# A change to a kernel

A Trainium2 kernel in raw Bass. Each change is traced through the code before it is run; then its result is given, and at the end why.

## The inputs

From the reference program:

~~~python
kernel_name = 'mk_seq_preln_d1_jaxref_r4_7b5705'
_drawn_inputs = setup_inputs
def setup_inputs(seed: int=0):
    np.random.seed(seed)
    _w = jnp.asarray
    def _L0_attn_setup():
        import jax, jax.numpy as jnp
        import numpy as np
        D_MODEL = 512
        N_HEADS = 32
        N_KV_HEADS = 8
        D_K = D_MODEL // N_HEADS
        REPS = N_HEADS // N_KV_HEADS
        B, S = (2, 512)
        key = jax.random.key(seed)
        ks = jax.random.split(key, 6)
        sd = 1.0 / np.sqrt(D_MODEL)
        return {'x': jax.random.normal(ks[0], (B, S, D_MODEL), jnp.float32), 'Wq': jax.random.normal(ks[1], (D_MODEL, N_HEADS * D_K), jnp.float32) * sd, 'bq': jnp.zeros((N_HEADS * D_K,), jnp.float32), 'Wk': jax.random.normal(ks[2], (D_MODEL, N_KV_HEADS * D_K), jnp.float32) * sd, 'bk': jnp.zeros((N_KV_HEADS * D_K,), jnp.float32), 'Wv': jax.random.normal(ks[3], (D_MODEL, N_KV_HEADS * D_K), jnp.float32) * sd, 'bv': jnp.zeros((N_KV_HEADS * D_K,), jnp.float32), 'Wo': jax.random.normal(ks[4], (N_HEADS * D_K, D_MODEL), jnp.float32) * sd, 'bo': jnp.zeros((D_MODEL,), jnp.float32)}
    _L0_attn_in = _L0_attn_setup()
    def _L0_ffn_setup():
        import jax, jax.numpy as jnp
        import numpy as np
        NUM_EXPERTS_PER_TOK = 2
        key = jax.random.key(seed)
        k1, k2, k3, k4 = jax.random.split(key, 4)
        B, S, D, O, E = (4, 512, 512, 512, 8)
        x = jax.random.normal(k1, (B, S, D), dtype=jnp.float32)
        gate_w = jax.random.normal(k2, (E, D), dtype=jnp.float32) * (1.0 / np.sqrt(D))
        expert_w = jax.random.normal(k3, (E, O, D), dtype=jnp.float32) * (1.0 / np.sqrt(D))
        expert_b = jax.random.normal(k4, (E, O), dtype=jnp.float32) * 0.01
        return {'x': x, 'gate_w': gate_w, 'expert_w': expert_w, 'expert_b': expert_b}
    _L0_ffn_in = _L0_ffn_setup()
    _d = {'L0_attn_x': _L0_attn_in['x'], 'L0_attn_Wq': _L0_attn_in['Wq'], 'L0_attn_bq': _L0_attn_in['bq'], 'L0_attn_Wk': _L0_attn_in['Wk'], 'L0_attn_bk': _L0_attn_in['bk'], 'L0_attn_Wv': _L0_attn_in['Wv'], 'L0_attn_bv': _L0_attn_in['bv'], 'L0_attn_Wo': _L0_attn_in['Wo'], 'L0_attn_bo': _L0_attn_in['bo'], 'L0_ffn_gate_w': _L0_ffn_in['gate_w'], 'L0_ffn_expert_w': _L0_ffn_in['expert_w'], 'L0_ffn_expert_b': _L0_ffn_in['expert_b']}
    _x0 = _d['L0_attn_x']
    _d['L0_attn_x'] = jax.random.normal(jax.random.fold_in(jax.random.key(seed), 1), (1, 2048, 512), dtype=_x0.dtype)
    del _x0
    return _d
def setup_inputs(seed=0):
    import zlib
    import numpy as np
    out = dict(_drawn_inputs(seed))
    spreads = {'L0_attn_bq': (0.0, 0.312),
     'L0_attn_bk': (0.0, 0.8),
     'L0_attn_bv': (0.0, 0.1),
     'L0_attn_bo': (0.0, 0.1)}
    factors = {'L0_ffn_expert_b': 8.0}
    for name, (base, spread) in spreads.items():
        noise = np.random.default_rng([zlib.crc32(name.encode()), seed]).standard_normal(out[name].shape)
        drawn = base * np.exp(spread * noise) if base else spread * noise
        out[name] = jnp.asarray(drawn.astype(out[name].dtype))
    for name, factor in factors.items():
        out[name] = (out[name] * factor).astype(out[name].dtype)
    return out
~~~

## The kernel

This version passes the check below. Parts that the changes do not touch are left out, as marked.

~~~python
from contextlib import ExitStack
import concourse.bass as bass
from concourse import mybir
ALU = mybir.AluOpType
ACT = mybir.ActivationFunctionType
AX = mybir.AxisListType
F32 = mybir.dt.float32
BF16 = mybir.dt.bfloat16
U32 = mybir.dt.uint32
F32R = mybir.dt.float32r
P = 128
EPS = 1e-5
def preln_attention_moe(nc, x, Wq, bq, Wk, bk, Wv, bv, Wo, bo, gate_w, expert_w, expert_b, out):
    _, T, D = x.shape
    E = gate_w.shape[1]
    KVD = Wk.shape[1]
    DK = 16
    G = KVD // DK
    REP = D // KVD
    KD = D // P
    CH = 512
    NC = T // CH
    TT = CH // P
    NKT = T // P
    NKC = T // CH
    N = G * NC
    SCALE = DK ** -0.5
    ONE = 2 * DK
    THIRD = ONE + 2
    ROWS = THIRD + DK
    HALVES = (0, 64)
    NQD = NKD = 3 * len(HALVES)
    PROJ = [(0, 0)] + [(0, u) for u in range(1, 5)] + [(c, 0) for c in range(1, NC)]
    EARLY = len(PROJ)
    PROJ += [(c, u) for c in range(1, NC) for u in range(1, 5)]
    PROJ_BANK = [u if p < EARLY else [0, 1, 6, 7][u - 1] for p, (c, u) in enumerate(PROJ)]
    SLOTS = 4
    KSLOTS = 4
    SPLIT, MAX_T = 9, 10
    PRING = 16
    UNITS = NKT * REP
    SBANKS = [0, 1, 7]
    RING = [("score", u) for u in range(UNITS)]
    RING.insert(REP * 2 + 3, ("outputs", 0))
    RING.insert(REP * MAX_T + 4, ("maxima", 0))
    assert len(RING) % len(SBANKS) == 0
    MUNITS = REP * TT * NKC // 2
    AHEAD = MUNITS - 2 * SPLIT
    def maximum_of(i, kt):
        return (i + 1, AHEAD + 2 * kt) if kt < SPLIT else (i + 2, 2 * (kt - SPLIT))
    NS = 2 * T // P + E - 1
    SR = 4
    slots_x = nc.dram_tensor("slots_x", [NS * P, D], F32).ap()
    slots_y = nc.dram_tensor("slots_y", [NS * P, D], F32).ap()
    q_parts = nc.dram_tensor("q_parts", [2, D, T], F32).ap()
    k_parts = nc.dram_tensor("k_parts", [2, KVD, T], F32).ap()
    heads_out = nc.dram_tensor("heads_out", [NC, P, TT, G + 1, REP * DK], F32).ap()
    x_t = x.rearrange("a (n p) d -> p (a n) d", p=P)
    out_t = out.rearrange("a (n p) d -> p (a n) d", p=P)
    with ExitStack() as ctx:
        def sb(name, shape, dt=F32):
            return ctx.enter_context(nc.sbuf_tensor(name, shape, dt))
        def sem(name):
            return ctx.enter_context(nc.semaphore(name))
        bank = ctx.enter_context(nc.psum_tensor("bank", [P, 8, CH], F32))
        v_cur = sb("v_cur", [P, NKT, 2 * DK])
        wg_sb = sb("wg_sb", [P, KD, E])
        be_sb = sb("be_sb", [P, D])
        ident = sb("ident", [P, P])
        bq_sb = sb("bq_sb", [P, KD])
        bk_sb = sb("bk_sb", [P, 1])
        bo_sb = sb("bo_sb", [P, D])
        ones = sb("ones", [P, P])
        before = sb("before", [P, P])
        before_tile = sb("before_tile", [P, NKT + 1, E])
        upto = sb("upto", [P, E, E])
        rev = sb("rev", [P, NKT, E])
        steps128 = sb("steps128", [P, E, NKT])
        slot_no = sb("slot_no", [1, NS, E])
        stats = sb("stats", [P, TT, 6])
        mv = sb("mv", [P, TT, 2])
        std = sb("std", [P, TT])
        rstd = sb("rstd", [P, TT])
        mv2 = sb("mv2", [P, NKT, 2])
        std2 = sb("std2", [P, NKT])
        rstd2 = sb("rstd2", [P, NKT])
        eps_sb = sb("eps_sb", [P, 1])
# ... lines 88 to 90 left out
        shift = sb("shift", [REP * TT, 2, P], F32R)
        o_acc = sb("o_acc", [P, CH])
        o_rec = sb("o_rec", [P, TT, REP, 1])
        o_norm = sb("o_norm", [P, TT, REP, DK])
        gates = sb("gates", [P, NKT, E])
        g_w = sb("g_w", [P, 2, NKT, 1])
# ... lines 97 to 100 left out
        def in_turn(*turns):
            made = []
            for turn in turns:
                with ExitStack() as stack:
                    made.append([stack.enter_context(nc.sbuf_tensor(name, shape, dt)) for name, shape, dt in turn])
            return made
        (xT, parts, qf), = in_turn(
            [("xT", [P, NC, KD, CH], F32), ("parts", [P, 5, 2, CH], F32R), ("qf", [P, 5, CH], F32)])
        with nc.sbuf_tensor("we_raw", [P, E, KD, D], F32) as we_raw:
            pass
# ... lines 111 to 133 left out
        ys = sb("ys", [P, SR, D])
        (x_all,), (q_st, k_st, arena_p, v_all) = in_turn(
            [("x_all", [P, NKT, D], F32)],
            [("q_st", [P, SLOTS, REP, CH], F32R),
             ("k_st", [P, KSLOTS, T], F32R),
             ("arena_p", [P, 8192], F32),
             ("v_all", [P, NKT, KVD], F32)])
        x2_all = sb("x2_all", [P, NKT, D])
        EA = 4
        (_, xg, xgT, lgT, _, atT_hi, atT_lo, at), (we_hi, x2T_hi, x2T_lo) = in_turn(
            [("we_hi_early", [P, EA, KD, D], F32R),
             ("xg", [P, 2, D], F32), ("xgT", [P, 2, KD, P], F32),
             ("lgT", [E, CH], F32),
             ("spare", [P, 3 * D], F32),
             ("atT_hi", [P, 2, KD, P], F32R), ("atT_lo", [P, 2, KD, P], F32R),
# ... lines 149 to 167 left out
        std_ready = sem("std_ready")
        xn_ready = sem("xn_ready")
        t_full = sem("t_full")
        t_evac = sem("t_evac")
# ... lines 172 to 175 left out
        hi_ready = sem("hi_ready")
        parts_ready = sem("parts_ready")
        parts_stored = sem("parts_stored")
        step_n = sem("step_n")
        k0_dma = sem("k0_dma")
        kr_dma = sem("kr_dma")
        q_dma = sem("q_dma")
        s_full = sem("s_full")
        p_ready = sem("p_ready")
# ... lines 185 to 190 left out
        neg_ready = sem("neg_ready")
        ones_ready = sem("ones_ready")
        step_m = sem("step_m")
        shift_dma = sem("shift_dma")
# ... lines 195 to 225 left out
        gd_ready = sem("gd_ready")
        ge_ready = sem("ge_ready")
        chosen_ready = sem("chosen_ready")
        tot_full = sem("tot_full")
        tot_ready = sem("tot_ready")
        rank_full = sem("rank_full")
        slots_ready = sem("slots_ready")
        expert_ready = sem("expert_ready")
        zero_dma = sem("zero_dma")
        sc_dma = [sem(f"sc_dma{b}") for b in range(SR)]
        gw_ready = sem("gw_ready")
        gT_full = sem("gT_full")
        gT_evac = sem("gT_evac")
        bias_full = sem("bias_full")
        bias_done = sem("bias_done")
        xs_dma = [sem(f"xs_dma{b}") for b in range(SR)]
        y_full = sem("y_full")
        y_evac = sem("y_evac")
        ys_dma = [sem(f"ys_dma{b}") for b in range(SR)]
        yt_dma = [sem(f"yt_dma{b}") for b in range(SR)]
        sum1 = sem("sum1")
        sum2 = sem("sum2")
        out_dma = sem("out_dma")
        sp_passed = sem("sp_passed")
        dve_passed = sem("dve_passed")
        def ring_bank(entry):
            return SBANKS[RING.index(entry) % len(SBANKS)]
        B_OUT, B_MAX = ring_bank(("outputs", 0)), ring_bank(("maxima", 0))
        block = ctx.enter_context(nc.Block())
        @block.gpsimd
        def _(pool):
            pool.memset(ident[:, :], 0.0).then_inc(pool_step, 1)
            pool.wait_ge(pool_step, 1)
            pool.affine_select(out=ident[:, :], in_=ident[:, :], compare_op=ALU.not_equal, fill=1.0,
                               base=0, pattern=[[-1, P]], channel_multiplier=1).then_inc(ident_ready, 1)
            pool.memset(ones[:, :], 1.0).then_inc(pool_step, 1)
            pool.memset(before[:, :], 1.0).then_inc(pool_step, 1)
            pool.memset(upto[:, :, :], 1.0).then_inc(pool_step, 1)
            pool.wait_ge(pool_step, 4)
            pool.affine_select(out=before[:, :], in_=before[:, :], compare_op=ALU.is_gt, fill=0.0,
                               base=0, pattern=[[1, P]], channel_multiplier=-1).then_inc(pool_step, 1)
            pool.affine_select(out=upto[:, :, :], in_=upto[:, :, :], compare_op=ALU.is_ge, fill=0.0,
                               base=0, pattern=[[1, E], [-1, E]], channel_multiplier=0).then_inc(pool_step, 1)
            pool.iota(rev[:, :, :], [[0, NKT], [-1, E]], base=E, channel_multiplier=0,
                      allow_small_or_imprecise_dtypes=True).then_inc(pool_step, 1)
            pool.iota(steps128[:, :, :], [[0, E], [P, NKT]], base=0, channel_multiplier=0,
                      allow_small_or_imprecise_dtypes=True).then_inc(pool_step, 1)
            pool.iota(slot_no[:, :, :], [[1, NS], [0, E]], base=0, channel_multiplier=0,
                      allow_small_or_imprecise_dtypes=True).then_inc(pool_step, 1)
            pool.wait_ge(eye_ready, 1)
            pool.affine_select(out=before_tile[:, :, :], in_=before_tile[:, :, :], compare_op=ALU.is_gt, fill=0.0,
                               base=0, pattern=[[E, NKT + 1], [0, E]], channel_multiplier=-1).then_inc(pool_step, 1)
            pool.dma_start(wo_raw[:, :, :], Wo.rearrange("(k p) n -> p k n", p=P)).then_inc(wo_dma, 16)
            pool.wait_ge(pool_step, 10)
            pool.wait_ge(ident_ready, 1)
            pool.memset(k_st[ONE:THIRD, :, :].bitcast(F32), 1.0).then_inc(ones_ready, 1)
            pool.memset(k_st[64 + ONE:64 + THIRD, :, :].bitcast(F32), 0.0).then_inc(ones_ready, 1)
            pool.wait_ge(ones_ready, 2)
            def place_values(g):
                pool.tensor_copy(v_cur[:, :, 0:DK], v_all[:, :, bass.ds(g * DK, DK)]).then_inc(v_ready, 1)
            for p, (c, u) in enumerate(PROJ):
                if p == EARLY:
                    pool.wait_ge(xn_ready, NKT)
                    pool.wait_ge(parts_ready, p)
                    pool.memset(q_st[64 + ONE:64 + THIRD, :, :, :].bitcast(F32), 0.0).then_inc(ones_ready, 1)
                    pool.wait_ge(ones_ready, 3)
                if p == EARLY + 4:
                    pool.wait_ge(parts_ready, p)
                    pool.wait_ge(v_evac, NC)
                    place_values(0)
                    pool.wait_ge(v_ready, 1)
                pool.wait_ge(hi_ready, p + 1)
                pool.tensor_tensor(parts[:, u, 1, :], qf[:, u, :], parts[:, u, 0, :].bitcast(F32),
                                   ALU.subtract).then_inc(parts_ready, 1)
            pool.wait_ge(parts_stored, 16 * len(PROJ))
            pool.wait_ge(consts, 4)
            for z in range(NS):
                pool.dma_start(slots_x[z * P:(z + 1) * P, :], be_sb[:, :]).then_inc(zero_dma, 16)
                pool.wait_ge(zero_dma, 16 * (z + 1))
            pool.dma_start(be_sb[0:E, :], expert_b).then_inc(wc_dma, 16)
            pool.dma_start(bo_sb[:, :], bo.partition_broadcast(P)).then_inc(wc_dma, 16)
            pool.dma_start(wg_sb[:, :, :], gate_w.rearrange("(k p) n -> p k n", p=P)).then_inc(wc_dma, 16)
            pool.wait_ge(proj_full, len(PROJ))
            def load_expert(e):
                pool.dma_start(we_raw[:, bass.ds(e, 1), :, :].squeeze(1),
                               expert_w[bass.ds(e, 1)].squeeze(0).rearrange("(k p) n -> p k n", p=P)).then_inc(wc_dma, 16)
            load_expert(0)
            assert E == G
            with pool.Fori(1, G) as g:
                pool.wait_ge(pv_done, PRING // REP + NKT * NC * g)
                place_values(g)
                load_expert(g)
            pool.wait_ge(wc_dma, 16 * (3 + E))
            pool.wait_ge(s_full, UNITS * N)
            for c in range(NC):
                pool.dma_start(x2_all[:, c * TT:(c + 1) * TT, :], x_t[:, c * TT:(c + 1) * TT, :]).then_inc(xr_dma, 16)
                pool.wait_ge(xr_dma, 16 * (c + 1))
                for t in range(TT):
                    tile = x2_all[:, c * TT + t, :]
                    pool.tensor_tensor(tile, tile, bo_sb[:, :], ALU.add).then_inc(xb_ready, 1)
            pool.wait_ge(slots_ready, 1)
            for n in range(NKT):
                pool.wait_ge(xn2_ready, n + 1)
                for a in range(2):
                    pool.indirect_dma_start(slots_x, bass.IndirectOffsetOnAxis(ap=slot_i[:, a, n:n + 1], axis=0),
                                            xn2[:, n % SR, :], None).then_inc(sc_dma[n % SR], 16)
            for b in range(SR):
                pool.wait_ge(ys_dma[b], 16 * (len(range(b, NS, SR)) + 1))
            pool.wait_ge(xt_evac, 2 + NS)
            for n in range(NKT):
                pool.wait_ge(sum2, n + 1)
                for a, buf in enumerate((xs, ys)):
                    pool.indirect_dma_start(buf[:, n % SR, :], None, slots_y,
                                            bass.IndirectOffsetOnAxis(ap=slot_i[:, a, n:n + 1],
                                                                      axis=0)).then_inc(yt_dma[n % SR], 16)
        @block.sync
        def _(sp):
            for t in range(TT):
                sp.dma_start(x_all[:, t, :], x_t[:, t, :]).then_inc(x0_dma[t], 16)
            for t in range(TT):
                sp.wait_ge(x0_dma[t], 16)
                sp.sem_inc(x_ready, 1)
            sp.wait_ge(wa_dma, 16 * 9)
            for c in range(1, NC):
                sp.dma_start(x_all[:, c * TT:(c + 1) * TT, :], x_t[:, c * TT:(c + 1) * TT, :]).then_inc(x_dma[c], 16)
            for c in range(1, NC):
                sp.wait_ge(x_dma[c], 16)
                sp.sem_inc(x_ready, 1)
            def wait_first(s, value):
                sp.wait_ge(s, value)
                sp.sem_inc(sp_passed, 1)
            def store_parts(p):
                c, u = PROJ[p]
                sp.wait_ge(parts_ready, p + 1)
                dst = k_parts if u == 0 else q_parts[:, (u - 1) * P:u * P, :]
                sp.dma_start(dst[:, :, c * CH:(c + 1) * CH].rearrange("a p s -> p a s"),
                             parts[:, u, :, :].bitcast(F32)).then_inc(parts_stored, 16)
            def load_keys(g, done):
                src = [k_parts[a].rearrange("(g d) s -> g d s", d=DK)[g] for a in range(2)]
                for r in HALVES:
                    for row, a in ((0, 0), (DK, 0), (THIRD, 1)):
                        sp.dma_start(k_st[r + row:r + row + DK, g % KSLOTS, :].bitcast(F32), src[a]).then_inc(done, 16)
            def load_queries(j):
                g, qc, slot = j // NC, j % NC, j % SLOTS
                src = [q_parts[a].rearrange("(f d) s -> d f s", d=DK)[:, g * REP:(g + 1) * REP, qc * CH:(qc + 1) * CH]
                       for a in range(2)]
                for r in HALVES:
                    for a in range(2):
                        sp.dma_start(q_st[r + a * DK:r + (a + 1) * DK, slot, :, :].bitcast(F32), src[a]).then_inc(q_dma, 16)
                    sp.dma_start(q_st[r + THIRD:r + ROWS, slot, :, :].bitcast(F32), src[0]).then_inc(q_dma, 16)
                sp.wait_ge(q_dma, 16 * NQD * (j + 1))
            def place_shift(j):
                sp.wait_ge(neg_ready, 1 + j + 1)
                for a in range(2):
                    dst = q_st[ONE + a:ONE + a + 1, j % SLOTS, :, :].bitcast(F32)
                    sp.dma_start(dst.rearrange("o h (t q) -> o (h t) q", t=TT),
                                 shift[:, a, :].bitcast(F32)).then_inc(shift_dma, 16)
                sp.wait_ge(shift_dma, 1 + 32 * (j + 1))
            def store_heads(i):
                wait_first(onorm_ready, 1 + i + 1)
                slot = i + NC - 1
                dst = heads_out[bass.ds(slot % NC, 1)].squeeze(0)
                sp.dma_start(dst[:, :, bass.ds(slot // NC, 1), :].squeeze(2),
                             o_norm[:, :, :, :].rearrange("p t h d -> p t (h d)")).then_inc(o_dma, 16)
            for p in range(EARLY):
                store_parts(p)
            sp.wait_ge(parts_stored, 16 * EARLY)
            load_keys(0, k0_dma)
            load_queries(0)
            for c in range(1, NC):
                for p in range(EARLY + 4 * (c - 1), EARLY + 4 * c):
                    store_parts(p)
                if c == NC - 2:
                    place_shift(0)
                sp.wait_ge(parts_stored, 16 * (EARLY + 4 * c))
                load_queries(c)
            for g in range(1, KSLOTS):
                load_keys(g, kr_dma)
            for i in range(N - 2):
                store_heads(i)
                place_shift(i + 1)
                if i + SLOTS < N:
                    sp.wait_ge(s_full, UNITS * (i + 1))
                    if i % NC == NC - 1 and i // NC + KSLOTS < G:
                        load_keys(i // NC + KSLOTS, kr_dma)
                        sp.wait_ge(kr_dma, 16 * NKD * (i // NC + KSLOTS))
                    load_queries(i + SLOTS)
            def load_heads(c):
                src = heads_out[bass.ds(c, 1)].squeeze(0)
                sp.dma_start(at[:, bass.ds((c + 1) % 2, 1), :, :].squeeze(1),
                             src[:, :, 1:G + 1, :].rearrange("p t g f -> p t (g f)")).then_inc(at_dma, 16)
            sp.wait_ge(o_dma, 1 + 16 * (N - 2))
            sp.wait_ge(v_ready, G)
            load_heads(0)
            store_heads(N - 2)
            place_shift(N - 1)
            store_heads(N - 1)
            sp.wait_ge(o_dma, 1 + 16 * N)
            sp.wait_ge(at_dma, 16)
            sp.wait_ge(pv_done, PRING // REP + NKT * N)
            load_heads(1)
            store_heads(N)
            sp.wait_ge(o_dma, 1 + 16 * (N + 1))
            with sp.Fori(2, NC) as c:
                wait_first(at_full, TT * (c - 1))
                wait_first(at_dma, 16 * c)
                load_heads(c)
            def load_slots(s, b):
                sp.dma_start(xs[:, b, :], slots_x[bass.ds(s * P, P), :]).then_inc(xs_dma[b], 16)
            def store_slots(s, b):
                wait_first(y_evac, SR + s + 1)
                sp.dma_start(slots_y[bass.ds(s * P, P), :], ys[:, b, :]).then_inc(ys_dma[b], 16)
# ... lines 438 to 456 left out
        def _(act):
# ... lines 458 to 468 left out
            def deviation(c):
                act.wait_ge(mv_ready, c + 1)
                act.activation(std[:, :], mv[:, :, 1], ACT.Sqrt, bias=eps_sb[:, 0:1]).then_inc(std_ready, 1)
            def evacuate_transposes(c):
                for t in range(TT):
                    act.wait_ge(t_full, c * TT + t + 1)
                    act.activation(xT[:, c, :, t * P:(t + 1) * P],
                                   bank[:, 6 + t % 2, :].rearrange("p (k s) -> p k s", k=KD),
                                   ACT.Copy).then_inc(t_evac, 1)
            def evacuate_projection(p):
                u = PROJ[p][1]
                act.wait_ge(proj_full, p + 1)
                bias = bk_sb[:, 0:1] if u == 0 else bq_sb[:, u - 1:u]
                act.activation(qf[:, u, :], bank[:, PROJ_BANK[p], :], ACT.Identity, bias=bias).then_inc(proj_evac, 1)
                act.wait_ge(proj_evac, p + 1)
                act.activation(parts[:, u, 0, :], qf[:, u, :], ACT.Copy).then_inc(hi_ready, 1)
# ... lines 485 to 491 left out
            for c in range(1, NC):
# ... lines 493 to 496 left out
                evacuate_projection(4 + c)
            for p in range(EARLY, len(PROJ)):
                if PROJ[p][1] == 1:
                    act.wait_ge(parts_stored, 16 * p)
                evacuate_projection(p)
                if p == EARLY + 3:
                    act.wait_ge(wo_dma, 16)
                    act.activation(wo_hi[:, :, :], wo_raw[:, :, :], ACT.Copy).then_inc(wo_split, 1)
                    act.activation(table_warm[:, 1:2], eps_sb[:, :], ACT.Exp)
            def copy_outputs(i):
                act.wait_ge(pv_done, PRING // REP + NKT * i)
                act.activation(o_acc[:, :], bank[:, 6, :], ACT.Copy).then_inc(o_ready, 1)
# ... lines 509 to 517 left out
            copy_outputs(N)
            def hi(dst, src):
                return act.activation(dst, src, ACT.Copy)
            def expert_hi(e):
                hi(we_hi[:, bass.ds(e, 1), :, :].squeeze(1), we_raw[:, bass.ds(e, 1), :, :].squeeze(1)).then_inc(we_split, 1)
            def attention_hi(n, t):
                act.wait_ge(at_full, n + 1)
                hi(atT_hi[:, t % 2, :, :], bank[:, 2 + t % 2, :].rearrange("p (k s) -> p k s", k=KD)).then_inc(at_hi, 1)
            def gate_evac(g, t):
                act.wait_ge(gt_full, g + 1)
                act.activation(xgT[:, t % 2, :, :], bank[:, t % 2, :].rearrange("p (k s) -> p k s", k=KD),
                               ACT.Copy).then_inc(gt_evac, 1)
            def logits_evac(k):
                act.wait_ge(lg_full, k + 1)
                act.activation(lgT[:, :], bank[0:E, 6, :], ACT.Copy).then_inc(lgT_ready, 1)
# ... lines 533 to 559 left out
            def transposed_hi(q, b):
                act.wait_ge(xt_full, q + 1)
                hi(x2T_hi[:, b, :, :], bank[:, 5 + b, :].rearrange("p (k s) -> p k s", k=KD)).then_inc(xt_hi, 1)
            def output_evac(s, b):
                act.wait_ge(y_full, s + 1)
                act.wait_ge(ys_dma[b], 16 * (s // SR) + 16)
                act.activation(ys[:, b, :], bank[:, b, :], ACT.Copy).then_inc(y_evac, 1)
# ... lines 567 to 571 left out
                for b in range(2):
                    act.wait_ge(gT_full, 2 * m + b + 1)
                    act.activation(g_padT[:, b, :], bank[:, 7, b * P:(b + 1) * P], ACT.Copy).then_inc(gT_evac, 1)
            def slot_step(s, b):
                if not (isinstance(s, int) and s == NS - 1):
                    transposed_hi(s + 1, (b + 1) % 2)
                output_evac(s, b)
            transposed_hi(0, 0)
            with act.Fori(0, NS // SR) as m:
                for b in range(SR):
                    slot_step(m * SR + b, b)
            for s in range(NS // SR * SR, NS):
                slot_step(s, s % SR)
        @block.tensor
        def _(pe):
            pe.wait_ge(ident_ready, 1)
            pe.wait_ge(consts, 4)
            def transpose_chunk(c):
                for t in range(TT):
                    pe.wait_ge(xn_ready, c * TT + t + 1)
                    pe.wait_ge(t_evac, c * TT + t + 1)
                    for k in range(KD):
                        mm = pe.transpose(bank[:, 6 + t % 2, k * P:(k + 1) * P], xn[:, t, k * P:(k + 1) * P], ident[:, :])
                    mm.then_inc(t_full, 1)
            def projection_step(p, k):
                c, u = PROJ[p]
                before_p = [q for q in range(p) if PROJ_BANK[q] == PROJ_BANK[p]]
                if k == 0 and before_p:
                    pe.wait_ge(proj_evac, before_p[-1] + 1)
                w = wk_sb[:, k, :] if u == 0 else wq_sb[:, k, (u - 1) * P:u * P]
                mm = pe.matmul(bank[:, PROJ_BANK[p], :], w, xT[:, c, k, :], start=(k == 0), stop=(k == KD - 1))
                if k == KD - 1:
                    mm.then_inc(proj_full, 1)
            for c in range(NC):
                transpose_chunk(c)
                if c == 0:
                    pe.wait_ge(wa_dma, 16 * 9)
                pe.wait_ge(t_evac, 2 + TT * (c + 1))
                for k in range(KD):
                    projection_step(0 if c == 0 else 4 + c, k)
                if c > 0:
                    pe.wait_ge(v_evac, c)
                for t in range(TT):
                    for k in range(KD):
                        mm = pe.matmul(bank[:, 5, t * KVD:(t + 1) * KVD], xT[:, c, k, t * P:(t + 1) * P],
                                       wv_sb[:, k, :], start=(k == 0), stop=(k == KD - 1))
                mm.then_inc(v_full, 1)
                if c == 0:
                    for p in range(1, 5):
                        for k in range(KD):
                            projection_step(p, k)
            def max_half(j, m, q):
                h, qt, half = m // (2 * TT), m // 2 % TT, m % 2
                if q == 0:
                    pe.wait_ge(m_done, MUNITS * j + m + 1)
                return pe.matmul(bank[:, 2 + 2 * (m % 2) + q, :], q_st[64:64 + ROWS, j % SLOTS, h, qt * P:(qt + 1) * P],
                                 k_st[64:64 + ROWS, j // NC % KSLOTS, (2 * half + q) * CH:(2 * half + q + 1) * CH],
                                 start=True, stop=True)
            def max_unit(j, m):
                max_half(j, m, 0)
                max_half(j, m, 1).then_inc(m_full, 1)
            def max_transpose(j):
                pe.wait_ge(maxq_ready, j + 1)
                pe.transpose(bank[0:REP * TT, B_MAX, 0:P], max_q[:, :], ident[:, :]).then_inc(mT_full, 1)
            def ring_bank_free(i, entry):
                r = RING.index(entry) - len(SBANKS)
                kind, u = RING[r]
                if r < 0:
                    pe.wait_ge(p_ready, UNITS * i + u - UNITS + len(SBANKS) + 1)
                elif kind == "score":
                    pe.wait_ge(p_ready, len(SBANKS) + UNITS * i + u + 1)
                elif kind == "outputs":
                    pe.wait_ge(onorm_ready, 2 + i)
                else:
                    pe.wait_ge(neg_ready, min(i, N - 2) + 3)
            def score_unit(i, u):
                kt, h = u // REP, u % REP
                ring_bank_free(i, ("score", u))
                pe.matmul(bank[:, ring_bank(("score", u)), :], k_st[0:ROWS, i // NC % KSLOTS, kt * P:(kt + 1) * P],
                          q_st[0:ROWS, i % SLOTS, h, :], start=True, stop=True).then_inc(s_full, 1)
            def value_product(i, kt):
                pe.wait_ge(p_ready, len(SBANKS) + UNITS * i + REP * (kt + 1))
                for h in range(REP):
                    mm = pe.matmul(bank[32 * h:32 * h + 32, 6, :], v_cur[:, kt, :],
                                   probs[:, (REP * kt + h) % PRING, :],
                                   start=(kt == 0), stop=(kt == NKT - 1))
                mm.then_inc(pv_done, 1)
            def output_transpose(i):
                pe.wait_ge(o_ready, i + 1)
                if i == N:
                    pe.wait_ge(p_ready, len(SBANKS) + UNITS * N)
                else:
                    ring_bank_free(i, ("outputs", 0))
                for t in range(TT):
                    mm = pe.transpose(bank[:, B_OUT, t * P:(t + 1) * P], o_acc[:, t * P:(t + 1) * P], ident[:, :])
                mm.then_inc(oT_full, 1)
            steps = [(p, k) for p in range(EARLY, len(PROJ)) for k in range(KD)]
            ALONE = 14
            for p, k in steps[:ALONE]:
                projection_step(p, k)
            pe.wait_ge(proj_evac, EARLY)
            pe.wait_ge(v_evac, NC)
            pe.wait_ge(k0_dma, 16 * NKD)
            pe.wait_ge(ones_ready, 3)
            pe.wait_ge(q_dma, 16 * NQD)
            rest, units = len(steps) - ALONE, MUNITS + AHEAD
            for n in range(units):
                j, m = divmod(n, MUNITS)
                if n == MUNITS:
                    pe.wait_ge(q_dma, 16 * NQD * 2)
                max_unit(j, m)
                if n == MUNITS + 1:
                    done = [q for q, _ in steps[:ALONE + n * rest // units] if PROJ_BANK[q] == B_MAX]
                    pe.wait_ge(proj_evac, done[-1] + 1)
                    max_transpose(0)
                if (n + 1) * rest // units > n * rest // units:
                    p, k = steps[ALONE + n * rest // units]
                    if n > MUNITS and k == 0 and PROJ_BANK[p] == B_MAX:
                        pe.wait_ge(neg_ready, 1 + 1)
                    projection_step(p, k)
            pe.wait_ge(proj_evac, len(PROJ))
            def attention_step(i, kt):
                j, m = maximum_of(i, kt)
                with_max = j < N
                if kt == 0:
                    pe.wait_ge(shift_dma, 1 + 32 * (i + 1))
                if kt == SPLIT and with_max:
                    pe.wait_ge(q_dma, 16 * NQD * (j + 1))
                    if j == NC:
                        pe.wait_ge(kr_dma, 16 * NKD * (KSLOTS - 1))
                    elif j % NC == 0 and j // NC >= KSLOTS:
                        pe.wait_ge(kr_dma, 16 * NKD * (j // NC))
                score_unit(i, REP * kt)
                if with_max:
                    max_half(j, m, 0)
                score_unit(i, REP * kt + 1)
                if with_max:
                    max_half(j, m, 1).then_inc(m_full, 1)
                score_unit(i, REP * kt + 2)
                if kt >= 1:
                    if kt == 1:
                        pe.wait_ge(v_ready, i // NC + 1)
                        pe.wait_ge(o_ready, i + 1)
                    value_product(i, kt - 1)
                elif i > 0:
                    value_product(i - 1, NKT - 1)
                if kt == 2:
                    output_transpose(i)
                if kt == MAX_T and i < N - 1:
                    ring_bank_free(i, ("maxima", 0))
                    max_transpose(i + 1)
                if with_max:
                    max_half(j, m + 1, 0)
                score_unit(i, REP * kt + 3)
                if with_max:
                    max_half(j, m + 1, 1).then_inc(m_full, 1)
            for i in range(N):
                for kt in range(NKT):
                    attention_step(i, kt)
            value_product(N - 1, NKT - 1)
            output_transpose(N)
            def product(out_, lhs, rhs, first=True, last=True):
                terms = [(lhs[0], rhs[0]), (lhs[1], rhs[0]), (lhs[0], rhs[1])]
                for q, (a, w) in enumerate(terms):
                    for k in range(KD):
                        mm = pe.matmul(out_, a(k), w(k), start=(q == 0 and k == 0), stop=(q == 2 and k == KD - 1))
                return mm
            pe.wait_ge(m_done, 2 + MUNITS * N)
            pe.wait_ge(o_ready, N + 1)
            pe.wait_ge(p_ready, len(SBANKS) + UNITS * N)
            pe.wait_ge(wlo_ready, 1)
            def transpose_attention(n, t, half):
                pe.wait_ge(at_evac, n + 1)
                for k in range(KD):
                    mm = pe.transpose(bank[:, 2 + t % 2, k * P:(k + 1) * P], at[:, half, t, k * P:(k + 1) * P], ident[:, :])
                mm.then_inc(at_full, 1)
            def gate_transpose(g):
                pe.wait_ge(xg_ready, g + 1)
                pe.wait_ge(gt_evac, g + 1)
                for k in range(KD):
                    mm = pe.transpose(bank[:, g % 2, k * P:(k + 1) * P], xg[:, g % 2, k * P:(k + 1) * P], ident[:, :])
                mm.then_inc(gt_full, 1)
            def gate_logits(g):
                k, t = g // TT, g % TT
                if t == 0 and k > 0:
                    pe.wait_ge(lgT_ready, k)
                pe.wait_ge(gt_evac, 2 + g + 1)
                for d in range(KD):
                    mm = pe.matmul(bank[0:E, 6, t * P:(t + 1) * P], wg_sb[:, d, :], xgT[:, g % 2, d, :],
                                   start=(d == 0), stop=(d == KD - 1))
                if t == TT - 1:
                    mm.then_inc(lg_full, 1)
            def logits_back(k):
                pe.wait_ge(lgT_ready, k + 1)
                for t in range(TT):
                    n = k * TT + t
                    mm = pe.transpose(bank[:, 7, n * E:(n + 1) * E], lgT[:, t * P:(t + 1) * P], ident[0:E, 0:E])
                return mm
            def attention_chunk(c, half):
                for t in range(TT):
                    n, g = c * TT + t, (c - 1) * TT + t
                    if c < NC:
                        if t < TT - 1:
                            transpose_attention(n + 1, t + 1, half)
                        elif c < NC - 1:
                            pe.wait_ge(at_dma, 16 * (c + 2))
                            transpose_attention(n + 1, 0, 1 - half)
                        pe.wait_ge(at_evac, 2 + n + 1)
                        pe.wait_ge(x2_ready, n + 1)
# ... lines 781 to 796 left out
            logits_back(NC - 1).then_inc(gl_full, 1)
            def transpose_x(q, b, src):
                pe.wait_ge(xt_evac, q + 1)
                for k in range(KD):
                    mm = pe.transpose(bank[:, 5 + b, k * P:(k + 1) * P], src[:, k * P:(k + 1) * P], ident[:, :])
                mm.then_inc(xt_full, 1)
            def halves(b):
                return [lambda k: x2T_hi[:, b, k, :], lambda k: x2T_lo[:, b, k, :]]
            pe.wait_ge(chosen_ready, 1)
            pe.matmul(bank[:, 4, 256:256 + P], chosen[:, 0:NKT, :].rearrange("p n e -> p (n e)"), ones[:, :],
                      start=True, stop=True).then_inc(tot_full, 1)
            pe.wait_ge(tot_ready, 1)
# ... lines 809 to 820 left out
            def transpose_slots(s, b):
                pe.wait_ge(xs_dma[b], 16 * (s // SR) + 16)
                transpose_x(s, b % 2, xs[:, b, :])
            def slot_step(s, b):
                expert = pe.value_load(expert_i[0:1, bass.ds(s, 1)], min_val=0, max_val=E - 1)
                if not (isinstance(s, int) and s == NS - 1):
                    transpose_slots(s + 1, (b + 1) % SR)
                pe.wait_ge(xt_evac, 2 + s + 1)
                pe.wait_ge(y_evac, s + 1)
                product(bank[:, b, :], halves(b % 2),
                        [lambda k: we_hi[:, bass.ds(expert, 1), k, :].squeeze(1),
                         lambda k: we_lo[:, bass.ds(expert, 1), k, :].squeeze(1)]).then_inc(y_full, 1)
# ... lines 833 to 842 left out
        def _(dve):
# ... lines 844 to 848 left out
            dve.memset(eps_sb[:, :], EPS).then_inc(consts, 1)
            dve.memset(v_cur[:, :, DK:2 * DK], 1.0).then_inc(consts, 1)
            dve.memset(g_pad[:, :, :], 0.0).then_inc(consts, 1)
            dve.memset(be_sb[:, :], 0.0).then_inc(consts, 1)
            dve.wait_ge(ident_ready, 1)
            dve.reduce_sum(gates[:, 0, :], ident[:, :].rearrange("p (n e) -> p e n", e=E), AX.X).then_inc(consts, 1)
            dve.wait_ge(consts, 5)
            dve.tensor_copy(before_tile[:, :, :], gates[:, 0:1, :].to_broadcast([P, NKT + 1, E])).then_inc(eye_ready, 1)
            def chain(s, base):
                n = [0]
                def link(ins):
                    n[0] += 1
                    ins.then_inc(s, 1)
                    dve.wait_ge(s, base + n[0])
                    dve.sem_inc(dve_passed, 1)
                return link
            STEPS_N = TT * 2 + 1
            def normalise_chunk(c):
# ... lines 867 to 877 left out
                for t in range(TT):
                    dve.tensor_scalar(xn[:, t, :], x_all[:, bass.ds(c * TT + t, 1), :].squeeze(1), mv[:, t, 0:1],
                                      rstd[:, t:t + 1], ALU.subtract, ALU.mult).then_inc(xn_ready, 1)
            def evacuate_values(c):
                dve.wait_ge(v_full, c + 1)
                dve.tensor_tensor(v_all[:, c * TT:(c + 1) * TT, :], bank[:, 5, :].rearrange("p (t n) -> p t n", t=TT),
                                  bv_sb[:, :, :], ALU.add).then_inc(v_evac, 1)
# ... lines 885 to 889 left out
            def reduce_unit(j, m):
                dve.wait_ge(m_full, MUNITS * j + m + 1)
                dve.reduce_max(max_kc[:, m:m + 1], bank[:, 2 + 2 * (m % 2):4 + 2 * (m % 2), :].rearrange("p a s -> p (a s)"),
                               AX.X).then_inc(m_done, 1)
            def combine_max(j):
                dve.wait_ge(m_done, 2 + MUNITS * (j + 1))
                dve.reduce_max(max_q[:, :], max_kc[:, :].rearrange("p (r c) -> p r c", c=2),
                               AX.X).then_inc(maxq_ready, 1)
            def make_shift(j, part):
                maxima = bank[0:REP * TT, B_MAX, 0:P]
                if part == 0:
                    dve.wait_ge(mT_full, j + 1)
                    dve.wait_ge(shift_dma, 1 + 32 * j)
                    dve.tensor_scalar(shift[:, 0, :], maxima, -1.0, None, ALU.mult).then_inc(step_m, 1)
                else:
                    dve.wait_ge(step_m, j + 1)
                    dve.scalar_tensor_tensor(shift[:, 1, :], maxima, -1.0, shift[:, 0, :].bitcast(F32),
                                             ALU.mult, ALU.subtract).then_inc(neg_ready, 1)
            def normalise(i):
                dve.wait_ge(oT_full, i + 1)
                dve.wait_ge(o_dma, 1 + 16 * i)
                o = bank[:, B_OUT, :].rearrange("p (t h f) -> p t h f", t=TT, h=REP)
                dve.reciprocal(o_rec[:, :, :, :], o[:, :, :, DK:DK + 1]).then_inc(rec_ready, 1)
                dve.wait_ge(rec_ready, i + 1)
                dve.tensor_tensor(o_norm[:, :, :, :], o[:, :, :, 0:DK], o_rec[:, :, :, :].to_broadcast([P, TT, REP, DK]),
                                  ALU.mult).then_inc(onorm_ready, 1)
            for m in range(MUNITS):
# ... lines 917 to 923 left out
            def round_(i):
                last = isinstance(i, int) and i == N - 1
                for kt in range(NKT):
                    for half in range(2):
                        j, m = maximum_of(i, kt)
                        if not isinstance(i, int) or j < N:
                            reduce_unit(j, m + half)
                        if kt == 2 and half == 0:
                            normalise(i)
                        part = 2 * (kt - MAX_T) + half
                        if 0 <= part < 2 and not last:
                            make_shift(i + 1, part)
# ... lines 936 to 947 left out
            def expert_lo(e):
                dve.wait_ge(we_split, e + 1)
                dve.tensor_tensor(we_lo[:, bass.ds(e, 1), :, :].squeeze(1), we_raw[:, bass.ds(e, 1), :, :].squeeze(1),
                                  we_hi[:, bass.ds(e, 1), :, :].squeeze(1), ALU.subtract).then_inc(elo_ready, 1)
            def attention_lo(n, t):
                dve.wait_ge(at_hi, n + 1)
                dve.tensor_tensor(atT_lo[:, t % 2, :, :], bank[:, 2 + t % 2, :].rearrange("p (k s) -> p k s", k=KD),
                                  atT_hi[:, t % 2, :, :], ALU.subtract).then_inc(at_evac, 1)
            STEPS_C = TT * 2 + 2
            def gate_tile(g, t):
                dve.wait_ge(gt_evac, g + 1)
                dve.sem_inc(dve_passed, 1)
                dve.tensor_scalar(xg[:, t % 2, :], x2_all[:, bass.ds(g, 1), :].squeeze(1),
                                  mv2[:, bass.ds(g, 1), 0], rstd2[:, bass.ds(g, 1)],
                                  ALU.subtract, ALU.mult).then_inc(xg_ready, 1)
            def deviations(c):
                dve.wait_ge(std2_ready, c)
                dve.reciprocal(rstd2[:, bass.ds(TT * (c - 1), TT)], std2[:, bass.ds(TT * (c - 1), TT)]).then_inc(step_c, 1)
                dve.wait_ge(step_c, STEPS_C * c)
                dve.sem_inc(dve_passed, 1)
            def attention_chunk(c, with_gate, last):
                base = STEPS_C * c
                def passed(step):
                    dve.wait_ge(step_c, base + step)
                    dve.sem_inc(dve_passed, 1)
# ... lines 973 to 1005 left out
            def normalise_tile(n, b):
                dve.tensor_scalar(xn2[:, b, :], x2_all[:, bass.ds(n, 1), :].squeeze(1),
                                  mv2[:, bass.ds(n, 1), 0], rstd2[:, bass.ds(n, 1)],
                                  ALU.subtract, ALU.mult).then_inc(xn2_ready, 1)
            def transposed_lo(q, b):
                dve.wait_ge(xt_hi, q + 1)
                dve.tensor_tensor(x2T_lo[:, b, :, :], bank[:, 5 + b, :].rearrange("p (k s) -> p k s", k=KD),
                                  x2T_hi[:, b, :, :], ALU.subtract).then_inc(xt_evac, 1)
# ... lines 1014 to 1019 left out
            link(dve.tensor_copy(logits[:, :, :], bank[:, 7, 0:NKT * E].rearrange("p (n e) -> p n e", e=E)))
            def choose(src, a, mask):
                link(dve.reduce_max(top[:, 2 * a, :, :].squeeze(2), src[:, :, :], AX.X))
                link(dve.tensor_tensor(pick[:, :, :], src[:, :, :], top[:, 2 * a, :, :].to_broadcast(tok), ALU.is_equal))
                link(dve.tensor_tensor(pick[:, :, :], pick[:, :, :], rev[:, :, :], ALU.mult))
                link(dve.reduce_max(top[:, 2 * a + 1, :, :].squeeze(2), pick[:, :, :], AX.X))
                link(dve.tensor_tensor(mask[:, :, :], rev[:, :, :], top[:, 2 * a + 1, :, :].to_broadcast(tok),
                                       ALU.is_equal))
            choose(logits, 0, first)
# ... lines 1029 to 1035 left out
            link(dve.tensor_copy(counts[:, :], bank[:, 4, P:P + E]))
            link(dve.tensor_tensor(grid[:, :, :], counts[:, :].unsqueeze(2).to_broadcast([P, E, NKT]), steps128[:, :, :],
                                   ALU.is_gt))
            link(dve.reduce_sum(tiles_of[:, 0, :], grid[:, :, :], AX.X))
            link(dve.tensor_tensor(grid8[:, :, :], tiles_of[:, 0:1, :].to_broadcast([P, E, E]), upto[:, :, :], ALU.mult))
            link(dve.reduce_sum(tiles_of[:, 1, :], grid8[:, :, :], AX.X))
            link(dve.tensor_tensor(tiles_of[:, 2, :], tiles_of[:, 1, :], tiles_of[:, 0, :], ALU.subtract))
            link(dve.tensor_scalar(tiles_of[:, 2, :], tiles_of[:, 2, :], float(P), None, ALU.mult))
            link(dve.tensor_tensor(pick[:, :, :], bank[:, 4, 0:P].rearrange("p (n e) -> p n e", e=E),
                                   tiles_of[:, 2:3, :].to_broadcast(tok), ALU.add))
            link(dve.tensor_tensor(logits[:, :, :], pick[:, :, :], first[:, :, :], ALU.mult))
            link(dve.tensor_tensor(logits2[:, :, :], pick[:, :, :], second[:, :, :], ALU.mult))
            link(dve.reduce_sum(slot_f[:, 0, :], logits[:, :, :], AX.X))
            link(dve.reduce_sum(slot_f[:, 1, :], logits2[:, :, :], AX.X))
            dve.tensor_copy(slot_i[:, :, :], slot_f[:, :, :]).then_inc(slots_ready, 1)
            link(dve.tensor_tensor(expert_cmp[:, :, :], tiles_of[0:1, 1:2, :].to_broadcast([1, NS, E]),
                                   slot_no[:, :, :], ALU.is_le))
            link(dve.reduce_sum(expert_f[:, :], expert_cmp[:, :, :], AX.X))
# ... lines 1054 to 1058 left out
            link(dve.tensor_tensor(g_w[:, 1, :, :], g_exp[:, 1, :, :], g_w[:, 0, :, :], ALU.mult))
            link(dve.tensor_tensor(first[:, :, :], first[:, :, :], g_w[:, 0, :, :].to_broadcast(tok), ALU.mult))
            link(dve.tensor_tensor(second[:, :, :], second[:, :, :], g_w[:, 1, :, :].to_broadcast(tok), ALU.mult))
            link(dve.tensor_tensor(gates[:, :, :], first[:, :, :], second[:, :, :], ALU.add))
            def gate_columns(n, b):
                dve.tensor_copy(g_pad[:, b, 0:E], gates[:, bass.ds(n, 1), :].squeeze(1)).then_inc(gw_ready, 1)
            def add_bias(n, b):
                tile = x2_all[:, bass.ds(n, 1), :].squeeze(1)
                dve.wait_ge(bias_full, n + 1)
                dve.tensor_tensor(tile, bank[:, b, :], tile, ALU.add).then_inc(bias_done, 1)
# ... lines 1069 to 1092 left out
_INS = ["L0_attn_x", "L0_attn_Wq", "L0_attn_bq", "L0_attn_Wk", "L0_attn_bk", "L0_attn_Wv", "L0_attn_bv",
        "L0_attn_Wo", "L0_attn_bo", "L0_ffn_gate_w", "L0_ffn_expert_w", "L0_ffn_expert_b"]
def kernel(**inputs):
# ... lines 1096 to 1100 left out
    for name in _INS:
# ... lines 1102 to 1110 left out
        args.append(nc.dram_tensor(f"in_{name}", a.shape, mybir.dt.from_np(a.dtype), kind="ExternalInput").ap())
    out = nc.dram_tensor("out_y", arrays["in_L0_attn_x"].shape, F32, kind="ExternalOutput").ap()
    preln_attention_moe(nc, *args, out)
    r = run_bass_kernel_spmd(nc, [arrays], core_ids=[0])
    return r.results[0]["out_y"]
~~~

## The check

Each version is built for the chip and then run in the instruction-level simulator with its race detector on. The run must end, and the outputs must be finite and agree with the reference within bounds. A version can fail by a data race, a semaphore race, a deadlock, NaN or inf, wrong values, a read of memory that it has not written, or a refusal by the build. The simulator fills memory that was never written with NaN and refuses most reads of bytes that still belong to an earlier tile.

## Change 1, to the kernel above

~~~diff
--- before.py
+++ after.py
@@ -624,8 +624,8 @@
                 h, qt, half = m // (2 * TT), m // 2 % TT, m % 2
                 if q == 0:
                     pe.wait_ge(m_done, MUNITS * j + m + 1)
-                return pe.matmul(bank[:, 2 + 2 * (m % 2) + q, :], q_st[64:64 + ROWS, j % SLOTS, h, qt * P:(qt + 1) * P],
-                                 k_st[64:64 + ROWS, j // NC % KSLOTS, (2 * half + q) * CH:(2 * half + q + 1) * CH],
+                return pe.matmul(bank[:, 2 + 2 * (m % 2) + q, :], q_st[0:ROWS, j % SLOTS, h, qt * P:(qt + 1) * P],
+                                 k_st[0:ROWS, j // NC % KSLOTS, (2 * half + q) * CH:(2 * half + q + 1) * CH],
                                  start=True, stop=True)
             def max_unit(j, m):
                 max_half(j, m, 0)
~~~

### Trace

1. The diff has one hunk, in `max_half`. The stationary operand moves from `q_st[64:64 + ROWS, j % SLOTS, h, ...]` to `q_st[0:ROWS, ...]`, and the moving operand from `k_st[64:64 + ROWS, ...]` to `k_st[0:ROWS, ...]`. Output banks 2 to 5, and the semaphores `m_done` and `m_full`, are unchanged.

2. Constants: DK=16, ONE=32, THIRD=34, ROWS=50, T=2048, NC=4, KVD=128, G=8, REP=4, N=32, SLOTS=4, MUNITS=32, AHEAD=14. Both operands now start at partition 0 with 50 rows. They start together at an allowed row position and remain F32R in SBUF, so the matmul is legal. The shape [128, 512] still fills one bank.

3. Who writes `k_st` rows 0 to 49? `load_keys` loops over `HALVES = (0, 64)` and writes rows 0-15, 16-31 and 34-49 for r=0. Rows 32-33 come from `pool.memset(k_st[ONE:THIRD, :, :].bitcast(F32), 1.0)`. The PE waits `k0_dma, 16 * NKD` and `ones_ready, 3` before the first unit. Every row is covered under its own name.

4. Who writes `q_st` rows 0 to 49? `load_queries` with r=0 writes rows 0-15, 16-31 and 34-49. Rows 32-33 are absent from it. The only printed writer of those two rows is `place_shift`, through `q_st[ONE + a:ONE + a + 1, j % SLOTS, :, :]`. The Pool memset `q_st[64 + ONE:64 + THIRD, :, :, :]` covers rows 96-97, which the old operand read and the new one does not.

5. When does `place_shift(0)` run? It begins with `sp.wait_ge(neg_ready, 1 + j + 1)`. `neg_ready` is raised by `make_shift`, after `mT_full`, which follows `max_transpose(0)`. That waits `maxq_ready`, and `combine_max(0)` waits `m_done, 2 + MUNITS * (j + 1)`, so all 32 units of j=0 have finished. In the PE loop, `max_transpose(0)` comes at n=33. Units n=0 to 31 therefore read slot 0, rows 32-33 before any shift can be placed. The order is forced on every schedule.

6. What do those bytes hold? `in_turn` places `x_all` first, closes it, and then places `q_st` first in the next turn at the same base. `x_all` has 16*512*4 = 32768 bytes per partition; `q_st` has 4*4*512*4 = 32768. They coincide exactly. Slot 0 is bytes 0-8191, which is `x_all` tiles 0 to 3, loaded over all 128 partitions by `sp.dma_start(x_all[:, t, :], ...)`. Rows 32-33 still hold x under the earlier name, so the read at n=0 meets bytes that the earlier tensor owns.

7. Does it recur? At n=32, j=1 reads slot 1, whose shift depends on j=1's own maxima. Slots 2 and 3 are the same. From j=4, slot 0 holds the shift of j=0, which is written memory. The last, j=31, reads slot 3 with the shift of j=27.

8. Would the values alone be wrong? Rows 32-33 of k are 1.0, so a stale pair adds a constant c per query. The max becomes max+c and the shift -(max+c), and softmax cancels a constant per query. From j=4 on, c is an earlier shift, so the exponent is bounded by differences of maxima. A stale finite value might thus survive arithmetically; the defect is the read itself.

9. Is there a race with `place_shift`? The write for j follows all maxima of j through `neg_ready`. The write for j=0 precedes max(4), since `attention_step(0, 0)` waits `shift_dma, 1 + 32 * (i + 1)` = 33 and max(4) starts in round 2. `load_queries(4)` waits `s_full` at 64, and the PE waits `q_dma` before max(4). No unordered pair appears.

10. Some declarations and act/dve lines are left out; the Pool, SP and PE lines that fill `q_st` are printed. `in_turn` shows the overlap, and the printed wait chain shows the missing write.

11. Forecast: the first `max_half` should be refused, because q_st[32:34, slot 0] has never been written as `q_st` and still holds `x_all`. This is certain and is met before any value can differ. If that ownership were not enforced, the run could even agree with the reference, which is the main uncertainty.

Verdict before the run: it reads memory that it has not written, or goes out of bounds (chance of passing: 10 in 100).

### Result

The version read memory that it had not written, or went out of bounds.

~~~text
RuntimeError: Attempt to read data for sbuf tensor q_st (id: 69) accessed memory that's potentially conflicting with
  - x_all (line 105, 
~~~

## Trying a fix

Steps 4 to 6 found this fault: the message names `q_st` (id: 69) against `x_all` (line 105; the rest is cut), the overlay of step 6. Rows 32-33 need a write as `q_st` before the first maximum, and zero keeps them neutral. The Pool memset of rows 96-97 already waits for `xn_ready`.

~~~diff
--- before.py
+++ after.py
@@ -289,5 +289,6 @@
                     pool.wait_ge(parts_ready, p)
                     pool.memset(q_st[64 + ONE:64 + THIRD, :, :, :].bitcast(F32), 0.0).then_inc(ones_ready, 1)
-                    pool.wait_ge(ones_ready, 3)
+                    pool.memset(q_st[ONE:THIRD, :, :, :].bitcast(F32), 0.0).then_inc(ones_ready, 1)
+                    pool.wait_ge(ones_ready, 4)
                 if p == EARLY + 4:
                     pool.wait_ge(parts_ready, p)
@@ -673,5 +674,5 @@
             pe.wait_ge(v_evac, NC)
             pe.wait_ge(k0_dma, 16 * NKD)
-            pe.wait_ge(ones_ready, 3)
+            pe.wait_ge(ones_ready, 4)
             pe.wait_ge(q_dma, 16 * NQD)
             rest, units = len(steps) - ALONE, MUNITS + AHEAD
~~~

All four slots get zeros in rows 32-33, and the PE waits for the fourth `ones_ready` increment before its first maximum. `place_shift(0)` follows that maximum through `neg_ready`, so the memset cannot race with it. From j=4 the maxima include the shift of j-4, a constant per query that softmax cancels; its alternating sum should stay small enough for the exponential. A left-out user of `ones_ready` and that numeric range are the remaining risks. Chance of passing: 85 in 100.

The patched version passed the check.

The run confirms that the zeroed rows satisfy the ownership check, that no race arises, and that the outputs stay within bounds; the patched version was not run on a chip. The patch cures the fault and keeps the move to rows 0-49. It does not restore neutral rows after the first four steps: from j=4 each maximum still includes the shift of j-4. Zeroing rows 32-33 again, ordered after a slot's last scores and before its next maxima, should mend that; it was not run.

## Why change 1 failed

The deciding rule comes from the check's statement: most reads of bytes that still belong to an earlier tensor are refused under the new name, and this matmul's read of `q_st` is one of them. Before the change, Pool's `memset` of `q_st[64 + ONE:64 + THIRD, ...]` had written rows 96-97, and the PE waited for it. Whether a chip is harmed is not settled (not run): it would read finite x, a per-query constant that softmax cancels in exact arithmetic.

The trace in hindsight. The verdict was right, and steps 4 to 6 decided it. Step 8 is false in "the exponent is bounded by differences of maxima". The largest score plus its shift equals minus the earlier shift in that slot; with zeros at the start, that is m0, one whole maximum, for j=4, and m4 - m0 for j=8. The patched version still carries these terms and passed, so they stayed within the bounds in the simulator. Step 10 errs in passing: no PE line fills `q_st`; the PE only reads it, and the printed writers are on Pool and SP. Whether the values with x in the four slots would have agreed with the reference is not settled. Step 11 naming the first `max_half` is consistent with the message but not confirmed by it.

To carry over. When a matmul operand is moved to another copy of the same data, list the writer of every row of the new range, and check that each write is ordered before the first read. A row filled only from that matmul's own result cannot meet this at the first use.
